# A change to a kernel

A Trainium2 kernel in raw Bass. Each change is traced through the code before it is run; then its result is given, and at the end why.

## The inputs

From the reference program:

~~~python
kernel_name = 'mk_decoder_preln_d1_seqx_r4_b2ba00'
~~~

The reference program's inputs, by name, type and shape:

~~~text
x: float32 [8, 256, 512]
ctx_2048: float32 [8, 256, 512]
mask_Bx1x2048_fk1: float32 [8, 1, 512]
L0_attn_Wq: float32 [2048, 512]
L0_attn_Wk: float32 [2048, 512]
L0_attn_Wv: float32 [2048, 512]
L0_attn_Wg: float32 [2048, 512]
L0_attn_Wo: float32 [512, 2048]
L0_attn_Ws1: float32 [16, 512]
L0_attn_Ws2: float32 [1024, 16]
L0_attn_bs2: float32 [1024]
L0_attn_g_norm_weight: float32 [128]
L0_xattn_Wq: float32 [256, 256]
L0_xattn_bq: float32 [256]
L0_xattn_Wk: float32 [256, 256]
L0_xattn_bk: float32 [256]
L0_xattn_Wv: float32 [256, 256]
L0_xattn_bv: float32 [256]
L0_ffn_weight1: bfloat16 [1408, 512]
L0_ffn_weight2: bfloat16 [1408, 512]
L0_ffn_weight3: bfloat16 [512, 1408]
~~~

## The kernel

This version passes the check below. Parts that the changes do not touch are left out, as marked.

~~~python
from contextlib import ExitStack
import numpy as np
import concourse.bass as bass
from concourse import mybir
F32 = mybir.dt.float32
F32R = mybir.dt.float32r
BF16 = mybir.dt.bfloat16
ALU = mybir.AluOpType
ACT = mybir.ActivationFunctionType
AX_X = mybir.AxisListType.X
B, T, D = 8, 256, 512
N_TOK = B * T
H, DK, M = 16, 128, 64
RANK = 16
P = 128
C = D // P
GROUPS = H // 2
HALVES = 2
HT = N_TOK // HALVES
UT = 512
UNITS = HT // UT
HTILES = HT // P
EPS = 1e-5
CLAMP = 32.0
NEG_ROOT = 1000.0
FF = 1408
FT = FF // P
NFLAT = FF * D // P
BLK = 64
SBLK = 64
NBLK = FF * D // BLK
BPP = NBLK // P
NSB = NBLK // SBLK
SBP = NSB // 2
XH, XD = 16, 16
PARTS = 8
# ... lines 37 to 42 stand in the diff
ESLOTS = 8
LEAD = 2
QUADS = 4 * B
STACK_K = 54
NF4 = (-1.0, -0.6962, -0.5251, -0.3949, -0.2844, -0.1848, -0.0911, 0.0,
       0.0796, 0.1609, 0.2461, 0.3379, 0.4407, 0.5626, 0.723, 1.0)
def to_bf16(a):
    u = np.asarray(a, np.float32).view(np.uint32).astype(np.uint64)
    u = (u + 0x7FFF + ((u >> 16) & 1)) & 0xFFFF0000
    return u.astype(np.uint32).view(np.float32)
def code_book():
    levels = to_bf16(np.array(NF4, np.float32))
    bits = np.arange(0, 0x3F81, dtype=np.uint32)
    pos = (bits << 16).view(np.float32)
    grid = np.concatenate([-pos[::-1], pos[1:]])
    dist = to_bf16(np.abs(grid[:, None] - levels[None, :]).astype(np.float32))
    idx = np.argmin(dist, axis=1)
    assert (np.diff(idx) >= 0).all()
    return levels, [float(grid[idx <= i].max()) for i in range(15)]
def after(eng, sem, value):
    if not (isinstance(value, int) and value <= 0):
        eng.wait_ge(sem, value)
class Scope(ExitStack):
    def __init__(self, nc, tag):
        super().__init__()
        self.nc, self.tag = nc, tag
        nc.disable_value_cache = True
    def sb(self, name, shape, dt=F32):
        return self.enter_context(self.nc.sbuf_tensor(f"{self.tag}_{name}", shape, dt))
    def banks(self, name, n=1):
        return self.enter_context(self.nc.psum_tensor(f"{self.tag}_{name}", [P, n, 512], F32))
# ... lines 74 to 82 left out
def nf4_operation(nc, j, k, w, neg, pos, lev, inv, deq, levels, edges):
# ... lines 84 to 86 left out
    def of_part(scales):
        cols = scales[:, bass.ds(PART // BLK * k, PART // BLK)]
        return cols.rearrange("p (b o) -> p b o", o=1).to_broadcast([P, PART // BLK, BLK])
    def below(tile, n):
        return V.tensor_scalar(tile, w, edges[6 - n], float(levels[6 - n]), ALU.is_le, ALU.mult)
    def above(tile, n):
        return V.tensor_scalar(tile, w, edges[7 + n], float(levels[8 + n]), ALU.is_gt, ALU.mult)
    if j == 0:
        return V.tensor_tensor(by_block(w), by_block(w), of_part(inv), ALU.mult)
    if j == 1:
        return below(neg, 0)
    if j == 2:
        return above(pos, 0)
    if j < 27:
        n, step = (j - 3) // 4 + 1, (j - 3) % 4
        if step == 0:
            return below(lev[:, 0], n)
        if step == 1:
            return above(lev[:, 1], n)
        if step == 2:
            return V.tensor_tensor(neg, neg, lev[:, 0], ALU.min)
        return V.tensor_tensor(pos, pos, lev[:, 1], ALU.max)
    if j == 27:
        return above(lev[:, 0], 7)
    if j == 28:
        return V.tensor_tensor(pos, pos, lev[:, 0], ALU.max)
# ... lines 113 to 119 stand in the diff
        acc = sb("acc", [P, HTILES, D])
        xs = sb("xs", [P, 4, D])
        xh = sb("xh", [P, C, HT], F32R)
        xl = sb("xl", [P, C, HT], F32R)
        stats = sb("stats", [P, 2, 6])
        mv = sb("mv", [P, HTILES, 2])
        vare = sb("vare", [P, HTILES])
        rstd = sb("rstd", [P, HTILES])
        half_neg = sb("half_neg", [P, 8])
        qk_raw, vg_raw = sb("qk_raw", [P, C, 512]), sb("vg_raw", [P, C, 512])
        wo_raw = sb("wo_raw", [P, 2, D])
        wqk_h, wqk_l = sb("wqk_h", [P, C, 512], F32R), sb("wqk_l", [P, C, 512], F32R)
        wvg_h, wvg_l = sb("wvg_h", [P, C, 512], F32R), sb("wvg_l", [P, C, 512], F32R)
        wo_h, wo_l = sb("wo_h", [P, 2, D], F32R), sb("wo_l", [P, 2, D], F32R)
# ... lines 134 to 141 stand in the diff
        ident = sb("ident", [P, P])
        rm = sb("rm", [P, 2, 2, UT])
        qr, kr = sb("qr", [P, 2, UT]), sb("kr", [P, 2, UT])
        v = sb("v", [P, 2, 4, 256])
        gs = sb("gs", [P, 2, 4, 256])
        es, enz = sb("es", [P, 2, 4, P]), sb("enz", [P, 2, 4, P])
        esT = sb("esT", [P, UT])
        aw = sb("aw", [P, 4, 384])
        okn = sb("okn", [P, 4, 2, M])
        prob = sb("prob", [P, 4, 2, M])
        okmax, oksum, okeps = sb("okmax", [P, 8]), sb("oksum", [P, 8]), sb("okeps", [P, 8])
        qvT = sb("qvT", [P, UT])
        sq = sb("sq", [P, 8, P])
        ms, mse, ors = sb("ms", [P, 8]), sb("mse", [P, 8]), sb("ors", [P, 8])
        ogf = sb("ogf", [P, 2, UT])
        ogh, ogl = sb("ogh", [P, 2, UT], F32R), sb("ogl", [P, 2, UT], F32R)
        wt = sb("wt", [P, UNITS, PART], BF16)
        neg, pos = sb("neg", [P, PART], BF16), sb("pos", [P, PART], BF16)
        lev = sb("lev", [P, 2, PART], BF16)
        inv, deq = sb("inv", [P, 3 * BPP]), sb("deq", [P, 3 * BPP], BF16)
        part_sum, mean = sb("part_sum", [P, 3]), sb("mean", [P, 3], BF16)
        qf, qi, smax = sb("qf", [SBP, 3, 2], BF16), sb("qi", [SBP, 3, 2]), sb("smax", [SBP, 3, 2])
        def small(tile, dt):
            cols = xs[0:SBP, tile // 2, 256 * (tile % 2):256 * (tile % 2) + (384 if dt == F32 else 192)]
            cols = cols if dt == F32 else cols.bitcast(BF16)
            return cols.rearrange("p (i a n) -> p i a n", i=3, a=2)
        listed, centred, coded, nearest, rebuilt = small(0, F32), small(2, BF16), small(3, BF16), small(4, F32), small(6, BF16)
        levels, edges = code_book()
        pj = banks("pj", 2)
        ps = banks("ps")
        paw = banks("paw", 2)
        pok = banks("pok")
        po = banks("po", 2)
        (const_in, x_loaded, acc_in, ws2_in, qk_in, vg_in, wo_in, qk_split, vg_split, wo_split, qk_hi, vg_hi, wo_hi,
         stats_done, var_eps, rstd_done, xn_done, xn_trans, xh_done, xl_done,
         ws1_hi, ws1_done, s1_ready, s1_copied, filled,
         s_ready, clipped, es_done, cum_ready, enz_done,
         qk_ready, roped_m, roped, vg_ready, v_done, g_tanh, gs_done,
         a_ready, a_masked, ok_ready, ok_scaled, ok_max, ok_sub, prob_exp, prob_sum, eps_done,
         prob_enz, qvT_ready, qvT_done, esT_ready, esT_done,
         w2_ready, w2_masked, o_ready, squared, ms_eps, ors_done, og_done,
         ogT_ready, ogf_done, ogh_done, ogl_done, y_ready, added, out_done,
         raw_0, raw_1, scaler_done, part_done, summed, inv_done, scale_step, flat_out, flat_in, deq_out, deq_loaded,
         x_first, ident_in_done, const_late, wt_0, wt_1, nf4_step, nf4_stored) = s.sems(
            "const_in x_loaded acc_in ws2_in qk_in vg_in wo_in qk_split vg_split wo_split qk_hi vg_hi wo_hi "
            "stats_done var_eps rstd_done xn_done xn_trans xh_done xl_done "
            "ws1_hi ws1_done s1_ready s1_copied filled "
            "s_ready clipped es_done cum_ready enz_done "
            "qk_ready roped_m roped vg_ready v_done g_tanh gs_done "
            "a_ready a_masked ok_ready ok_scaled ok_max ok_sub prob_exp prob_sum eps_done "
            "prob_enz qvT_ready qvT_done esT_ready esT_done "
            "w2_ready w2_masked o_ready squared ms_eps ors_done og_done "
            "ogT_ready ogf_done ogh_done ogl_done y_ready added out_done "
            "raw_0 raw_1 scaler_done part_done summed inv_done scale_step flat_out flat_in deq_out deq_loaded "
            "x_first ident_in_done const_late wt_0 wt_1 nf4_step nf4_stored")
        part_in = (wt_0, wt_1)
        raw_in = (raw_0, raw_1)
        SCALE_STEPS = 11
        LAST = ALL_UNITS - 1
        def began(n, k):
            return not isinstance(n, int) or n >= k
        def prepared(n):
            return isinstance(n, int) and n + 1 in PREPS
        def last_group(g):
            return isinstance(g, int) and g == ALL_GROUPS - 1
        def units(fori, unit, core, between=lambda half: None):
            for half in range(HALVES):
                n, g = UNITS * GROUPS * half, GROUPS * half
                unit(n, g, 0, None)
                unit(n + 1, g, 1, None)
                unit(n + 2, g + 1, 0, None)
                between(half)
                with fori(g + 1, g + GROUPS - 1) as i:
                    unit(UNITS * i + 1, i, 1, 4 * half + 3)
                    unit(UNITS * i + 2, i + 1, 0, 4 * half + 3)
                unit(n + 15, g + 7, 1, None)
            core(LAST, 1)
        block = s.enter_context(nc.Block())
        @block.sync
        def _(sp):
            def load_x(k):
                after(sp, xn_trans, 4 * k)
                sp.dma_start(xs[:], x_in[k // 2, :, 4 * (k % 2):4 * (k % 2) + 4, :]).then_inc(x_loaded, 16)
            def load_acc(half, p):
                sp.dma_start(acc[:, 4 * p:4 * p + 4, :], x_in[half, :, 4 * p:4 * p + 4, :]).then_inc(acc_in, 16)
            def load_raw(i):
                after(sp, scaler_done, 4 * (i - 1))
                sp.dma_start(acc[:, 4 * (i % 2):4 * (i % 2) + 4, 0:PART // 2].bitcast(BF16),
                             nf4_in[4 * i:4 * i + 4].rearrange("c p n -> p c n")).then_inc(raw_in[i % 2], 16)
            def load_qk(g, w):
                after(sp, qk_split, g)
                sp.dma_start(qk_raw[:], wqk[bass.ds(w, 1)].rearrange("g p c n -> p (g c) n")).then_inc(qk_in, 16)
            def load_vg(g, w):
# ... lines 235 to 244 stand in the diff
            def part(k, c, more):
                sp.wait_ge(nf4_step, NF4_OPS * k + NF4_OPS)
                sp.dma_start(nf4_out[bass.ds(k, 1)].rearrange("k p n -> (k p) n"), wt[:, c]).then_inc(nf4_stored, 16)
                if more:
                    sp.wait_ge(nf4_stored, 16 * k + 16)
                    sp.dma_start(wt[:, c], nf4_in[bass.ds(k + UNITS, 1)].rearrange("k p n -> (k p) n")).then_inc(part_in[c], 16)
            def store(half, p):
                n = UNITS * GROUPS * (half + 1) - UNITS + p
                for tt in range(4):
                    sp.wait_ge(added, 4 * n + tt + 1)
                    sp.dma_start(x1_out[half, :, 4 * p + tt, :], acc[:, 4 * p + tt, :]).then_inc(out_done, 16)
            def replace(p):
                store(0, p)
                sp.wait_ge(out_done, 64 * p + 64)
                load_acc(1, p)
            sp.dma_start(xs[:, 0:2, :], x_in[0, :, 0:2, :]).then_inc(x_first, 16)
            sp.dma_start(xs[:, 2:4, :], x_in[0, :, 2:4, :]).then_inc(x_loaded, 16)
            load_qk(0, 0)
            load_ws2(0, 0)
            load_vg(0, 0)
            load_raw(0)
            load_raw(1)
            load_x(1)
            load_out(0, 0)
            load_qk(1, 1)
            load_vg(1, 1)
            for i in range(2, 6):
# ... lines 272 to 285 stand in the diff
            sp.wait_ge(scale_step, SCALE_STEPS)
            sp.dma_start(deq_dram.rearrange("i (p a b) -> p i a b", p=SBP, a=2), rebuilt).then_inc(deq_out, 16)
            sp.wait_ge(deq_out, 16)
            sp.dma_start(deq[:].rearrange("p (i b) -> p i b", i=3), deq_dram.rearrange("i (p b) -> p i b", p=P)).then_inc(deq_loaded, 16)
            load_x(2)
            load_ws2(2, 2)
            part(0, 0, True)
            load_out(2, 2)
            with sp.Fori(3, GROUPS) as g:
                load_qk(g, g)
                load_vg(g, g)
                part(2 * g - 5, 1, True)
                load_ws2(g, g)
                load_out(g, g)
                part(2 * g - 4, 0, True)
            load_qk(8, 0)
            load_vg(8, 0)
            part(11, 1, True)
            load_ws2(8, 0)
            load_out(8, 0)
            load_qk(9, 1)
            load_x(3)
            load_vg(9, 1)
            replace(0)
            load_ws2(9, 1)
# ... lines 311 to 314 left out
            load_ws2(10, 2)
            part(12, 0, True)
            load_out(10, 2)
            with sp.Fori(11, 15) as g:
# ... lines 319 to 321 left out
                load_ws2(g, g - 8)
# ... lines 323 to 327 left out
            load_ws2(15, 7)
# ... lines 329 to 336 left out
        def _(act):
            def high_x(k):
                for tt in range(4):
                    t0 = UT * (k % 2) + P * tt
# ... lines 341 to 343 left out
            def high_qk(g):
                act.wait_ge(qk_in, 16 * (g + 1))
                after(act, qk_ready, 4 * UNITS * g)
                nc.scalar.activation(wqk_h[:], qk_raw[:], ACT.Copy).then_inc(qk_hi, 1)
            def high_vg(g):
                act.wait_ge(vg_in, 16 * (g + 1))
                after(act, vg_ready, 4 * UNITS * g)
                nc.scalar.activation(wvg_h[:], vg_raw[:], ACT.Copy).then_inc(vg_hi, 1)
            def high_wo(g):
                if isinstance(g, int) and g == 0:
                    act.wait_ge(const_late, 48)
                act.wait_ge(wo_in, 16 * (g + 1))
                after(act, y_ready, 4 * UNITS * g)
# ... lines 357 to 359 left out
            def gate(n, p, tt):
                act.wait_ge(vg_ready, 4 * n + tt + 1)
                if began(n, 2):
# ... lines 363 to 368 left out
            def turned_es(m):
                act.wait_ge(esT_ready, m + 1)
                after(act, w2_ready, 4 * m)
                nc.scalar.activation(esT[:], ps[:, 0, :], ACT.Copy).then_inc(esT_done, 1)
            def turned_qv(m):
                act.wait_ge(qvT_ready, m + 1)
                nc.scalar.activation(qvT[:], pok[:, 0, :], ACT.Copy).then_inc(qvT_done, 1)
# ... lines 376 to 389 left out
            def unit(n, g, p, k0):
                m, l = n - 1, n - 2
                if began(n, 2):
# ... lines 393 to 395 left out
                act.wait_ge(clipped, n + 1)
                nc.scalar.activation(es[:, p], es[:, p], ACT.Exp).then_inc(es_done, 1)
                if began(n, 1):
# ... lines 399 to 404 left out
                if began(n, 1):
# ... lines 406 to 411 left out
                if prepared(n):
                    high_x(PREPS[n + 1])
# ... lines 414 to 420 left out
            act.dma_start(ident[:], ident_in).then_inc(ident_in_done, 16)
            act.dma_start(ws1r[:], ws1).then_inc(const_in, 16)
            act.dma_start(rope[:], tables).then_inc(const_in, 16)
            act.dma_start(tri[:], masks[:, 1, 0:256].rearrange("p (a b) -> p a b", a=2)).then_inc(const_late, 16)
            act.dma_start(mask[:], masks[:, 0:2, :]).then_inc(const_late, 16)
            act.dma_start(gn[:], gnorm).then_inc(const_late, 16)
# ... lines 427 to 432 left out
        def _(pool):
# ... lines 434 to 453 left out
            def below_max(m):
# ... lines 455 to 457 left out
                nc.gpsimd.tensor_tensor(prob[:].rearrange("p t h m -> p (t h) m"), okn[:].rearrange("p t h m -> p (t h) m"),
                                        okmax[:].rearrange("p (a o) -> p a o", o=1).to_broadcast([P, 8, M]),
# ... lines 460 to 471 left out
            def unit(n, g, p, k0):
                m = n - 1
                if began(n, 2):
# ... lines 475 to 477 left out
                if began(n, 1):
# ... lines 479 to 481 left out
                if prepared(n):
                    inverse_roots(PREPS[n + 1])
# ... lines 484 to 486 left out
                if began(n, 1):
# ... lines 488 to 497 left out
            nc.gpsimd.memset(s1x[:], 1.0).then_inc(filled, 1)
# ... lines 499 to 505 left out
        def _(dve):
            def variances(k):
                if k:
                    dve.wait_ge(x_loaded, 16 * k + 16)
                for tt in range(4):
                    if k == 0 and tt in (0, 2):
                        dve.wait_ge((x_first, x_loaded)[tt // 2], 16)
                    i, seen = 4 * (k % 2) + tt, 2 * (4 * k + tt)
                    nc.vector.bn_stats(stats[:, tt % 2, :], xs[:, tt, :]).then_inc(stats_done, 1)
                    dve.wait_ge(stats_done, seen + 1)
                    nc.vector.bn_aggr(mv[:, i, :], stats[:, tt % 2, :]).then_inc(stats_done, 1)
                    dve.wait_ge(stats_done, seen + 2)
                    nc.vector.tensor_scalar(vare[:, i:i + 1], mv[:, i, 1:2], EPS, None, ALU.add).then_inc(var_eps, 1)
            def normalised(k):
                for tt in range(4):
                    i = 4 * (k % 2) + tt
                    dve.wait_ge(rstd_done, 4 * k + tt + 1)
                    nc.vector.tensor_scalar(xs[:, tt, :], xs[:, tt, :], mv[:, i, 0:1], rstd[:, i:i + 1],
                                            ALU.subtract, ALU.mult).then_inc(xn_done, 1)
            def low_x(k):
                for tt in range(4):
                    t0 = UT * (k % 2) + P * tt
                    dve.wait_ge(xh_done, 4 * k + tt + 1)
                    nc.vector.tensor_tensor(xl[:, :, t0:t0 + P], pj[:, tt % 2, :].rearrange("p (c t) -> p c t", c=C),
                                            xh[:, :, t0:t0 + P].bitcast(F32), ALU.subtract).then_inc(xl_done, 1)
            def scores_in(k):
# ... lines 532 to 540 stand in the diff
                                        ALU.min, ALU.max).then_inc(clipped, 1)
            def rotate(n, j):
                dve.wait_ge(qk_ready, 4 * n + j + 1)
                if j == 0:
                    after(dve, roped, 4 * n)
                if j == 2:
                    dve.wait_ge(roped, 4 * n + 2)
                turned = rm[:, j % 2].rearrange("p s (b t) -> p s b t", b=2)
                pb = pj[:, j % 2, :].rearrange("p (s b t) -> p s b t", s=1, b=2).to_broadcast([P, 2, 2, 256])
                table = rope[:].rearrange("p s (b t) -> p s b t", b=1).to_broadcast([P, 2, 2, 256])
                nc.vector.tensor_tensor(turned, pb, table, ALU.mult).then_inc(roped_m, 1)
            def inverse_sums(n, p):
                dve.wait_ge(cum_ready, n + 1)
                if began(n, 2):
                    dve.wait_ge(prob_enz, n - 1)
                nc.vector.reciprocal(enz[:, p], ps[:, 0, :].rearrange("p (t m) -> p t m", t=4)).then_inc(enz_done, 1)
            def a_evac(n, i):
                dve.wait_ge(a_ready, 4 * n + i + 1)
                after(dve, o_ready, 2 * n)
                nc.vector.tensor_tensor(aw[:, i, :], paw[:, i % 2, 0:384], mask[:, 0, :], ALU.mult).then_inc(a_masked, 1)
            def ok_chain(m, pm):
                dve.wait_ge(ok_ready, m + 1)
                dve.wait_ge(enz_done, m + 1)
                after(dve, qvT_ready, m)
                nc.vector.tensor_tensor(okn[:].rearrange("p t h m -> p t (h m)"),
                                        pok[:, 0, :].rearrange("p (t m) -> p t m", t=4), enz[:, pm],
                                        ALU.mult).then_inc(ok_scaled, 1)
                dve.wait_ge(ok_scaled, m + 1)
# ... lines 569 to 579 left out
            def w2_evac(m, i):
                dve.wait_ge(w2_ready, 4 * m + i + 1)
                nc.vector.tensor_tensor(aw[:, i, :], paw[:, i % 2, 0:384], mask[:, 1, :], ALU.mult).then_inc(w2_masked, 1)
# ... lines 583 to 649 left out
            def unit(n, g, p, k0):
                m, pm, l = n - 1, 1 - p, n - 2
                if isinstance(n, int) and n in (2, UNITS * GROUPS + 2):
# ... lines 653 to 655 left out
                if began(n, 2):
                    add_out(l, p, (0, 1))
                nf4(n, p, k0, 0)
                if began(n, 1):
                    ok_chain(m, pm)
                rotate(n, 1)
                if began(n, 1):
                    ok_sum(m)
                if began(n, 2):
                    add_out(l, p, (2, 3))
                if began(n, 1):
                    ok_eps(m)
                nf4(n, p, k0, 1)
                if prepared(n):
                    variances(PREPS[n + 1])
                rotate(n, 2)
                nf4(n, p, k0, 2)
                if isinstance(n, int) and n < 2:
                    scalers((3 * n, 3 * n + 1))
                rotate(n, 3)
                if isinstance(n, int) and n == 2:
                    rebuilt_scalers()
                if began(n, 1):
# ... lines 679 to 682 left out
                if began(n, 1):
                    w2_evac(m, 2)
                    w2_evac(m, 3)
                if isinstance(n, int) and n < 2:
                    scalers((3 * n + 2,))
                inverse_sums(n, p)
                if began(n, 1):
# ... lines 690 to 692 left out
                if began(n, 1):
# ... lines 694 to 698 left out
                if prepared(n):
                    normalised(PREPS[n + 1])
                if isinstance(n, int) and n == 1:
# ... lines 702 to 705 left out
                if prepared(n):
                    low_x(PREPS[n + 1])
                    scores_in(PREPS[n + 1])
# ... lines 709 to 726 left out
                    dve.wait_ge(deq_loaded, 16)
            units(dve.Fori, unit, core, scales_loaded)
        @block.tensor
        def _(pe):
            mm = nc.tensor.matmul
            def transposes_x(k, n, tiles):
                for tt in tiles:
                    pe.wait_ge(xn_done, 4 * k + tt + 1)
                    if tt < 2:
                        after(pe, gs_done, 4 * (n - 1) + 3 + tt)
                    else:
                        pe.wait_ge(xl_done, 4 * k + tt - 1)
                    for c in range(C):
                        last = nc.tensor.transpose(pj[:, tt % 2, c * P:(c + 1) * P], xs[:, tt, c * P:(c + 1) * P], ident[:])
                    last.then_inc(xn_trans, 1)
            def project_s1(k, n):
                pe.wait_ge(xl_done, 4 * k + 4)
                pe.wait_ge(ws1_done, 1)
                after(pe, enz_done, n)
                t0, i = UT * (k % 2), 0
                for wa, xa in ((ws1_h, xh), (ws1_l, xh), (ws1_h, xl)):
                    for c in range(C):
                        last = mm(ps[0:RANK, 0, :], wa[:, c, :], xa[:, c, t0:t0 + UT], start=i == 0, stop=i == 11)
                        i += 1
# ... lines 751 to 764 stand in the diff
                pe.wait_ge(es_done, n + 1)
                after(pe, esT_done, n)
                for b in range(2):
                    c0, c1 = 2 * b * P, (2 * b + 1) * P
                    mm(ps[:, 0, c0:c0 + P], tri[:, 0, :], es[:, p, 2 * b, :], start=True, stop=True)
                    mm(ps[:, 0, c1:c1 + P], tri[:, 1, :], es[:, p, 2 * b, :], start=True, stop=False)
                    last = mm(ps[:, 0, c1:c1 + P], tri[:, 0, :], es[:, p, 2 * b + 1, :], start=False, stop=True)
                last.then_inc(cum_ready, 1)
            def project_qk(n, g, p, j):
                if j == 0:
                    pe.wait_ge(qk_split, g + 1)
                if j < 2:
                    if isinstance(n, int) and n in PREPS:
                        pe.wait_ge(xl_done, 4 * PREPS[n] + 3 + j)
                    else:
                        pe.wait_ge(gs_done, 4 * (n - 1) + 3 + j)
                else:
                    pe.wait_ge(roped_m, 4 * n + j - 1)
                k = 0
                for wa, xa in ((wqk_h, xh), (wqk_l, xh), (wqk_h, xl)):
                    for c in range(C):
                        last = mm(pj[:, j % 2, :], wa[:, c, j * P:(j + 1) * P], xa[:, c, p * UT:(p + 1) * UT],
                                  start=k == 0, stop=k == 11)
                        k += 1
                last.then_inc(qk_ready, 1)
            def project_vg(n, g, p, tt):
# ... lines 791 to 796 left out
                t0 = p * UT + tt * P
                k = 0
                for xa, wa in ((xh, wvg_h), (xh, wvg_l), (xl, wvg_h)):
                    for c in range(C):
                        last = mm(pj[:, tt % 2, :], xa[:, c, t0:t0 + P], wa[:, c, :], start=k == 0, stop=k == 11)
                        k += 1
                last.then_inc(vg_ready, 1)
            def scores(n, b):
                if b == 0:
                    pe.wait_ge(roped, 4 * n + 4)
                    after(pe, w2_masked, 4 * n)
                else:
                    pe.wait_ge(a_masked, 4 * n + 2)
                t0 = b * 256
                for col, k0, q0, width in ((0, t0, t0, 256), (256, t0 + P, t0 + P, P)):
                    for half in range(2):
                        for h in range(2):
                            z = slice(64 * h, 64 * h + 64)
                            last = mm(paw[:, h, col:col + width], kr[z, half, k0:k0 + P], qr[z, half, q0:q0 + width],
                                      start=half == 0, stop=half == 1)
                            if col and half:
                                last.then_inc(a_ready, 1)
            def causal(out, lhs, right, b):
                mm(out(0), lhs[:, 0:P], right(2 * b), start=True, stop=True)
                mm(out(1), lhs[:, P:2 * P], right(2 * b), start=True, stop=False)
                return mm(out(1), lhs[:, 2 * P:3 * P], right(2 * b + 1), start=False, stop=True)
            def ok(m, pm):
                after(pe, qvT_done, m)
                for i in range(4):
                    b, h = i // 2, i % 2
                    pe.wait_ge(a_masked, 4 * m + i + 1)
                    last = causal(lambda t: pok[:, 0, (2 * b + t) * P + h * M:(2 * b + t) * P + (h + 1) * M],
                                  aw[:, i, :], lambda t: es[:, pm, t, h * M:(h + 1) * M], b)
                last.then_inc(ok_ready, 1)
            def transposes_es(m, pm):
                if isinstance(m, int) and m == LAST:
                    pe.wait_ge(enz_done, m + 1)
                else:
                    pe.wait_ge(clipped, m + 2)
                for tt in range(4):
                    last = nc.tensor.transpose(ps[:, 0, tt * P:(tt + 1) * P], es[:, pm, tt, :], ident[:])
                last.then_inc(esT_ready, 1)
            def transposes_qv(m):
                pe.wait_ge(prob_enz, m + 1)
                for tt in range(4):
                    last = nc.tensor.transpose(pok[:, 0, tt * P:(tt + 1) * P],
                                               okn[:, tt].rearrange("p h m -> p (h m)"), ident[:])
                last.then_inc(qvT_ready, 1)
            def weights2(m, i):
                b, h = i // 2, i % 2
                if i == 0:
                    pe.wait_ge(esT_done, m + 1)
                    pe.wait_ge(qvT_done, m + 1)
                if i < 2:
                    pe.wait_ge(a_masked, 4 * m + 3 + i)
                else:
                    pe.wait_ge(w2_masked, 4 * m + i - 1)
                t0, r = b * 256, slice(h * M, (h + 1) * M)
                mm(paw[:, i % 2, 0:256], esT[r, t0:t0 + P], qvT[r, t0:t0 + 256], start=True, stop=True)
                mm(paw[:, i % 2, 256:384], esT[r, t0 + P:t0 + 256], qvT[r, t0 + P:t0 + 256],
                   start=True, stop=True).then_inc(w2_ready, 1)
            def sum_scalers():
                pe.wait_ge(part_done, 1)
                pe.wait_ge(added, 4)
                mm(po[:, 0, 0:3], tri[:, 1, :], part_sum[:], start=True, stop=True).then_inc(summed, 1)
            def outputs(m, pm, b):
                if isinstance(m, int) and m == 1:
# ... lines 864 to 879 left out
            def project_out(l, g, tiles):
                pe.wait_ge(wo_split, g + 1)
                for tt in tiles:
# ... lines 883 to 887 left out
                    for h in range(2):
                        for oa, wa in ((ogh, wo_h), (ogh, wo_l), (ogl, wo_h)):
                            last = mm(po[:, tt % 2, :], oa[:, h, tt * P:(tt + 1) * P], wa[:, h, :], start=k == 0, stop=k == 5)
                            k += 1
                    last.then_inc(y_ready, 1)
            def unit(n, g, p, k0):
# ... lines 894 to 896 left out
                if began(n, 2):
                    project_out(l, g - 1, (0, 1))
                if began(n, 1):
                    ok(m, pm)
                project_qk(n, g, p, 1)
                if began(n, 2):
                    project_out(l, g - 1, (2, 3))
                if began(n, 1):
                    transposes_es(m, pm)
                project_qk(n, g, p, 2)
                if began(n, 1):
                    transposes_qv(m)
                if isinstance(n, int) and n == 2:
                    sum_scalers()
                project_qk(n, g, p, 3)
                if began(n, 1):
# ... lines 913 to 915 left out
                if began(n, 1):
# ... lines 917 to 919 left out
                if began(n, 1):
# ... lines 921 to 927 left out
                if prepared(n):
                    transposes_x(PREPS[n + 1], n + 1, (0, 1))
                if began(n, 1):
                    out_transposes(m, pm)
                if prepared(n):
                    transposes_x(PREPS[n + 1], n + 1, (2, 3))
                    project_s1(PREPS[n + 1], n + 1)
# ... lines 935 to 951 left out
def cross_attention(nc, x1_in, ctx_in, mask_in, mask_cols, mask_all, wq, wk, wv, bqk, bv, ident_in,
                    split_dram, rows_dram, max_dram, x2_out, third, bv_t, w_raw, w_flat):
    with Scope(nc, "x") as s:
        sb, banks = s.sb, s.banks
# ... lines 956 to 973 left out
        sums, att = sb("sums", [P, 2, 512]), sb("att", [P, 2, 512])
# ... lines 975 to 978 left out
        pd, pm, pa, pp = banks("pd", 3), banks("pm", 3), banks("pa"), banks("pp")
# ... lines 980 to 994 left out
        x_in = (x_in_0, x_in_1, x_in_2, x_in_3)
# ... lines 996 to 1005 left out
        def fill_stack(dma, b, w, e, seg, hp, sem):
            z = slice(64 * e + 16 * seg, 64 * e + 16 * seg + 16)
# ... lines 1008 to 1010 left out
        EARLY, LATE, WHOLE = slice(0, 2), slice(2, 8), slice(0, 8)
        @block.sync
        def _(sp):
            def load_x(b):
                after(sp, x2_stored, 32 * (b - 3))
                sp.dma_start(xt[:, b % 4], x1_in[b].rearrange("t p d -> p t d")).then_inc(x_in[b % 4], 16)
                sp.dma_start(mb[:, b % 4], mask_in[b:b + 1, :].to_broadcast([P, 512])).then_inc(x_in[b % 4], 16)
# ... lines 1018 to 1024 left out
            sp.dma_start(ident[:], ident_in).then_inc(const_in, 16)
# ... lines 1026 to 1029 left out
            def put_part(b, w, part):
                n = slice(2 * w, 2 * w + 2)
# ... lines 1032 to 1049 left out
            def rows(u):
# ... lines 1051 to 1094 left out
            rows(0)
# ... lines 1096 to 1098 left out
            for t in range(QUADS):
                b = t // 4
                for q in range(4):
# ... lines 1102 to 1105 left out
                    if q == 1 and t + 1 < QUADS:
                        rows(t + 1)
# ... lines 1108 to 1230 left out
        def _(dve):
            def norm_stats(b):
                dve.wait_ge(x_in[b % 4], 32 * (b // 4) + 32)
# ... lines 1234 to 1344 left out
        def _(pe):
            mm = nc.tensor.matmul
# ... lines 1347 to 1349 left out
            def project(b, j):
# ... lines 1351 to 1356 left out
                if j < 4:
                    w, src = ((wq_t, xn), (wk_t, cx))[j // 2]
                    for c in range(2):
                        last = mm(dst[:, 0, :], w[:, c, (j % 2) * P:(j % 2 + 1) * P], src[:, c, :], start=c == 0, stop=c == 1)
                else:
                    for k in range(2):
                        q = 2 * (j - 4) + k
                        for c in range(2):
                            last = mm(dst[:, 0, k * 256:(k + 1) * 256], cx[:, c, q * P:(q + 1) * P], wv_t[:, c, :],
                                      start=c == 0, stop=c == 1)
                last.then_inc(pp_ready, 1)
            def row_scores(u, q, i):
# ... lines 1369 to 1375 left out
                z = slice(64 * e, 64 * e + STACK_K - 1)
                mm(pm[:, k % 3, :], Q[b % 3][z, hp, q * P:(q + 1) * P], K[b % 3][z, hp, :], start=True, stop=True).then_inc(pm_ready, 1)
# ... lines 1378 to 1381 left out
            def dot(t, q, i):
# ... lines 1383 to 1387 left out
                z = slice(64 * e, 64 * e + STACK_K)
                mm(pd[:, n % 3, :], K[b % 3][z, hp, q * P:(q + 1) * P], Q[b % 3][z, hp, :], start=True, stop=True).then_inc(dot_ready, 1)
            def weighted(t, q):
# ... lines 1391 to 1398 left out
                for i in range(4):
                    k = 16 * t + 4 * q + i
                    pe.wait_ge(exp_done, k + 1)
                    last = mm(pa[32 * i:32 * i + 32, 0, :], vx[:, b % 3, q, head(t, i)].rearrange("p d k -> p (d k)"),
# ... lines 1403 to 1432 left out
def feed_forward(nc, x2_in, raw, ident_in, identb_in, out):
    G = N_TOK // 512
    with Scope(nc, "f") as s:
        sb, banks = s.sb, s.banks
# ... lines 1437 to 1445 left out
        pa, pb, po, pt = banks("pa", 2), banks("pb", 2), banks("po", 2), banks("pt", 2)
        (const_in, w_ready, taken_act, taken_dve, filled, x_in, r_in, stat, aggr, eps_done, rstd_done, xn_done,
         t_ready, xh_done, xl_done, a_ready, b_ready, sil_done, hf_done, hh_done, hl_done,
         y_ready, y_done, stored, carried) = s.sems(
            "const_in w_ready taken_act taken_dve filled x_in r_in stat aggr eps_done rstd_done xn_done "
# ... lines 1451 to 1455 left out
        for i, w in enumerate((w1, w2)):
            for r in range(FT):
                TILES.append((i, [(slice(r * D + c * P, r * D + (c + 1) * P)) for c in range(C)],
                              w[:, :, r * P:(r + 1) * P]))
        for r in range(FT):
            TILES.append((2, [slice(q * FF + r, q * FF + r + (P - 1) * FT + 1, FT) for q in range(4)],
                          w3[:, r, :].rearrange("p (d q) -> p q d", q=4)))
        @block.sync
        def _(sp):
            sp.dma_start(identb[:], identb_in).then_inc(const_in, 16)
            sp.dma_start(ident[:], ident_in).then_inc(const_in, 16)
            def load_x(g):
                after(sp, xn_done, 4 * g)
                sp.dma_start(xt[:], x2_in[bass.ds(g, 1)].rearrange("g t p d -> p (g t) d")).then_inc(x_in, 16)
            load_x(0)
            def step(g, more):
# ... lines 1472 to 1474 left out
                sp.dma_start(xr[:], x2_in[bass.ds(g, 1)].rearrange("g t p d -> p (g t) d")).then_inc(r_in, 16)
                for tt in range(4):
                    sp.wait_ge(y_done, 4 * g + tt + 1)
                    sp.dma_start(out[bass.ds(g, 1), tt].rearrange("g p d -> (g p) d"), xr[:, tt, :]).then_inc(stored, 16)
# ... lines 1479 to 1541 left out
        def _(dve):
            V = nc.vector
            def norm_stats(g):
                dve.wait_ge(x_in, 16 * g + 16)
# ... lines 1546 to 1615 left out
        def _(pe):
            mm = nc.tensor.matmul
# ... lines 1618 to 1636 left out
            def step(g, more):
                pe.wait_ge(xl_done, 4 * g + 4)
                for f in range(FT):
                    n = FT * g + f
                    for w, bank, ready, freed in ((w1, pa, a_ready, sil_done), (w2, pb, b_ready, hf_done)):
# ... lines 1642 to 1645 left out
                        for k, x in enumerate((xh, xl)):
                            for c in range(C):
                                last = mm(bank[:, f % 2, :], w[:, c, f * P:(f + 1) * P], x[:, c, :],
# ... lines 1649 to 1653 left out
                for tt in range(4):
                    pe.wait_ge(hl_done, FT * g + FT)
                    if tt >= 2:
                        pe.wait_ge(y_done, 4 * g + tt - 1)
                    else:
                        after(pe, y_done, 4 * g)
                    for k, h in enumerate((hh, hl)):
                        for f in range(FT):
                            last = mm(po[:, tt % 2, :], h[:, f, tt * P:(tt + 1) * P], w3[:, f, :],
                                      start=k + f == 0, stop=k * FT + f == 2 * FT - 1)
                    last.then_inc(y_ready, 1)
                    if tt == 0 and more:
                        transpose_x(g + 1, 2)
                        transpose_x(g + 1, 3)
            step(0, True)
            with pe.Fori(1, G - 1) as g:
                step(g, True)
            step(G - 1, False)
    clear(nc, s.used)
def decoder(nc, a, out):
    x1 = nc.dram_tensor("x1_scratch", [B, 2, P, D], F32).ap()
    x2 = nc.dram_tensor("x2_scratch", [B, 2, P, D], F32).ap()
    parts = nc.dram_tensor("parts_scratch", [2, 2, P, 2, 512], F32).ap()
    rows = nc.dram_tensor("rows_scratch", [B, 11, 512], F32).ap()
    maxima = nc.dram_tensor("maxima_scratch", [2, 16, P], F32).ap()
# ... lines 1679 to 1685 stand in the diff
        with Scope(nc, "x") as passing:
            third = [passing.sb(n, [P, XH // 2, 512], F32R) for n in ("Q2", "K2")]
            bv_t = passing.sb("bv", [P, 256])
        w_raw = kept.sb("raw", [P, 3, NFLAT], BF16)
        cross_attention(nc, x1, a["ctx"], a["mask"], a["maskc"], a["mask"], a["wq"], a["wk"], a["wv"], a["bqk"], a["bv"],
                        a["ident"], parts, rows, maxima, x2, third, bv_t, w_raw, weights)
        feed_forward(nc, x2.rearrange("(g b) t p d -> g (b t) p d", b=2), w_raw, a["ident"], a["identb"],
                     out.rearrange("(g b) (t p) d -> g (b t) p d", b=2, p=P))
def lay_out(i):
    c = np.ascontiguousarray
    def halves(w):
        return w.reshape(GROUPS, 2, 2, DK // 2, C, P).transpose(0, 5, 4, 2, 1, 3).reshape(GROUPS, P, C, 2, P)
    def heads(w):
        return w.reshape(GROUPS, 2, P, C, P).transpose(0, 4, 3, 1, 2)
    def paired(w):
        return w.reshape(XH // 4, 2, 2, XD, -1).transpose(1, 2, 3, 0, 4).reshape(256, -1)
    pos = np.arange(T, dtype=np.float32)
    freq = (1.0 / np.float32(10000.0) ** (np.arange(0, DK, 2, dtype=np.float32) / np.float32(DK))).astype(np.float32)
    ang = (pos[None, :] * freq[:, None]).astype(np.float32)
    cos, sin = np.cos(ang), np.sin(ang)
    tables = np.stack([np.concatenate([cos, cos]), np.concatenate([sin, sin])], axis=1).astype(np.float32)
    tri = np.triu(np.ones((P, P), np.float32))
    causal = np.concatenate([tri, np.ones((P, P), np.float32), tri], axis=1)
    return {
        "x": c(i["x"].reshape(HALVES, HTILES, P, D).transpose(0, 2, 1, 3)),
        "wqk": c(np.concatenate([halves(i["L0_attn_Wq"]), halves(i["L0_attn_Wk"])], axis=3).reshape(GROUPS, P, C, 512)),
        "wvg": c(np.concatenate([heads(i["L0_attn_Wv"]), heads(i["L0_attn_Wg"])], axis=3).reshape(GROUPS, P, C, 512)),
# ... lines 1713 to 1720 stand in the diff
               .transpose(0, 2, 1, 3).reshape(3 * PARTS, P, PART)),
        "identb": np.eye(P).astype(i["L0_ffn_weight1"].dtype),
        "ctx": c(i["ctx_2048"].reshape(B, 2, P, D).transpose(0, 2, 1, 3)),
        "mask": c(i["mask_Bx1x2048_fk1"].reshape(B, D)),
        "maskc": c(i["mask_Bx1x2048_fk1"].reshape(B, 4, P).transpose(2, 0, 1)),
        "wq": c(paired(i["L0_xattn_Wq"]).reshape(256, 2, P).transpose(2, 1, 0)),
        "wk": c(paired(i["L0_xattn_Wk"]).reshape(256, 2, P).transpose(2, 1, 0)),
        "wv": c(i["L0_xattn_Wv"].reshape(256, 2, P).transpose(2, 1, 0)),
        "bqk": c(np.concatenate([paired(i["L0_xattn_bq"]).reshape(2, P), paired(i["L0_xattn_bk"]).reshape(2, P)]).transpose(1, 0)),
        "bv": c(i["L0_xattn_bv"].reshape(1, 256)),
        "ident": np.eye(P, dtype=np.float32),
    }
def kernel(**inputs):
    import concourse.bacc as bacc
    from concourse.bass_utils import run_bass_kernel_spmd
    arrays = lay_out(inputs)
    nc = bacc.Bacc("TRN2", target_bir_lowering=False, num_devices=1)
    aps = {n: nc.dram_tensor(f"in_{n}", a.shape, mybir.dt.from_np(a.dtype), kind="ExternalInput").ap()
           for n, a in arrays.items()}
    out = nc.dram_tensor("out", [B, T, D], F32, kind="ExternalOutput").ap()
    decoder(nc, aps, out)
    r = run_bass_kernel_spmd(nc, [{f"in_{n}": a for n, a in arrays.items()}], core_ids=[0])
    return r.results[0]["out"]
~~~

## The check

Each version is built for the chip and then run in the instruction-level simulator with its race detector on. The run must end, and the outputs must be finite and agree with the reference within bounds. A version can fail by a data race, a semaphore race, a deadlock, NaN or inf, wrong values, a read of memory that it has not written, or a refusal by the build. The simulator fills memory that was never written with NaN and refuses most reads of bytes that still belong to an earlier tile. The race detector takes semaphore waits and drains, with what follows from them, as order. Queue order serves between TensorE's matmuls and transposes, except in the row-tile case below; on another engine it does not order a compute instruction's write after an earlier compute instruction's read, whatever the distance. It also counts as data races, when nothing orders them, two engines on one PSUM bank and 32-partition quadrant, reads included; two matmuls from different row tiles of one tiling mode into one bank and quadrant; and two Pool instructions in which different Q7 cores both read or both write the same 16 partitions, the cores being counted from each operand's start partition. A wait on an engine's compute instruction covers its earlier compute instructions. Most reads of SBUF or PSUM bytes last written under another tensor's name are refused, padding included.

## Change 1, to the kernel above

~~~diff
--- before.py
+++ after.py
@@ -37,6 +37,7 @@
 PART = NFLAT // PARTS
 NF4_PLACES = ((4, 6, 5, 4, 6, 6), (5, 7, 6, 0, 6, 7))
 NF4_OPS = 31
+STRIPS = 96 + RANK + 1
 PREPS = {0: 0, 1: 1, 16: 2, 17: 3}
 ALL_GROUPS = HALVES * GROUPS
 ALL_UNITS = UNITS * ALL_GROUPS
@@ -113,7 +114,7 @@
     if j == 29:
         return V.tensor_tensor(neg, neg, pos, ALU.add)
     return V.tensor_tensor(by_block(w), by_block(neg), of_part(deq), ALU.mult)
-def self_attention(nc, x_in, wqk, wvg, wo, gnorm, ws1, ws2, bs2, tables, masks, ident_in, x1_out,
+def self_attention(nc, x_in, wqk, wvg, wo, gnorm, ws1, ws2, tables, masks, ident_in, x1_out,
                    nf4_in, scaler_dram, deq_dram, nf4_out):
     with Scope(nc, "a") as s:
         sb, banks = s.sb, s.banks
@@ -134,8 +135,8 @@
         gn = sb("gn", [P, 1])
         ws1r = sb("ws1r", [P, C, RANK])
         ws1_h, ws1_l = sb("ws1_h", [P, C, RANK], F32R), sb("ws1_l", [P, C, RANK], F32R)
-        ws2x = sb("ws2x", [32 + RANK + 1, 2 * M])
-        s1x = sb("s1x", [32 + RANK + 1, UT])
+        ws2x = sb("ws2x", [STRIPS, 2 * M])
+        s1x = sb("s1x", [STRIPS, UNITS, P])
         rope = sb("rope", [P, 2, 256])
         mask = sb("mask", [P, 2, 384])
         tri = sb("tri", [P, 2, P])
@@ -235,10 +236,9 @@
                 after(sp, vg_split, g)
                 sp.dma_start(vg_raw[:], wvg[bass.ds(w, 1)].rearrange("g p c n -> p (g c) n")).then_inc(vg_in, 16)
             def load_ws2(g, w):
-                after(sp, s_ready, UNITS * g)
-                for r in (0, 32):
-                    sp.dma_start(ws2x[r:r + RANK, :], ws2[bass.ds(w, 1)].rearrange("g r n -> r (g n)")).then_inc(ws2_in, 16)
-                    sp.dma_start(ws2x[r + RANK:r + RANK + 1, :], bs2[bass.ds(w, 1), :]).then_inc(ws2_in, 16)
+                after(sp, s_ready, 4 * UNITS * g)
+                for r in range(0, P, 32):
+                    sp.dma_start(ws2x[r:r + RANK + 1, :], ws2[bass.ds(w, 1)].rearrange("g r n -> r (g n)")).then_inc(ws2_in, 16)
             def load_out(g, w):
                 after(sp, wo_split, g)
                 sp.dma_start(wo_raw[:], wo[bass.ds(w, 1)].rearrange("g p c n -> p (g c) n")).then_inc(wo_in, 16)
@@ -272,14 +272,14 @@
                 load_raw(i)
             sp.wait_ge(scaler_done, 24)
             sp.dma_start(scaler_dram.rearrange("i (p b) -> p i b", p=P), inv[:].rearrange("p (i b) -> p i b", i=3)).then_inc(flat_out, 16)
-            load_acc(0, 0)
-            load_acc(0, 1)
             sp.wait_ge(flat_out, 16)
             sp.wait_ge(xn_trans, 8)
             sp.dma_start(listed, scaler_dram.rearrange("i (p a b) -> p i a b", p=SBP, a=2)).then_inc(flat_in, 16)
+            load_ws2(1, 1)
+            load_acc(0, 0)
+            load_acc(0, 1)
             for c in range(UNITS):
                 sp.dma_start(wt[:, c], nf4_in[c]).then_inc(part_in[c], 16)
-            load_ws2(1, 1)
             load_out(1, 1)
             load_qk(2, 2)
             load_vg(2, 2)
@@ -532,9 +532,10 @@
                 p = k % 2
                 dve.wait_ge(s1_ready, k + 1)
                 dve.wait_ge(filled, 2)
-                nc.vector.tensor_copy(s1x[32 * p:32 * p + RANK, :], ps[0:RANK, 0, :]).then_inc(s1_copied, 1)
+                for tt in range(4):
+                    nc.vector.tensor_copy(s1x[32 * tt:32 * tt + RANK, p, :], ps[0:RANK, 0, tt * P:(tt + 1) * P]).then_inc(s1_copied, 1)
             def clip(n, p):
-                dve.wait_ge(s_ready, n + 1)
+                dve.wait_ge(s_ready, 4 * n + 4)
                 if began(n, 2):
                     dve.wait_ge(esT_ready, n - 1)
                 nc.vector.tensor_scalar(es[:, p], ps[:, 0, :].rearrange("p (t m) -> p t m", t=4), CLAMP, -CLAMP,
@@ -751,14 +752,12 @@
                 last.then_inc(s1_ready, 1)
             def project_s(n, g, p):
                 if isinstance(n, int) and n in PREPS:
-                    pe.wait_ge(s1_copied, PREPS[n] + 1)
+                    pe.wait_ge(s1_copied, 4 * PREPS[n] + 4)
                 pe.wait_ge(ws2_in, 64 * (g + 1))
                 after(pe, enz_done, n)
-                rows = slice(32 * p, 32 * p + RANK + 1)
                 for tt in range(4):
-                    last = mm(ps[:, 0, tt * P:(tt + 1) * P], s1x[rows, tt * P:(tt + 1) * P],
-                              ws2x[rows, :], start=True, stop=True)
-                last.then_inc(s_ready, 1)
+                    rows = slice(32 * tt, 32 * tt + RANK + 1)
+                    mm(ps[:, 0, tt * P:(tt + 1) * P], s1x[rows, p, :], ws2x[rows, :], start=True, stop=True).then_inc(s_ready, 1)
             def cumsum(n, p):
                 if isinstance(n, int) and n == 0:
                     pe.wait_ge(const_late, 48)
@@ -1679,7 +1678,7 @@
     scalers = nc.dram_tensor("scalers_scratch", [3, NBLK], F32).ap()
     rebuilt = nc.dram_tensor("rebuilt_scratch", [3, NBLK], BF16).ap()
     weights = nc.dram_tensor("weights_scratch", [3 * PARTS, P, PART], BF16).ap()
-    self_attention(nc, a["x"], a["wqk"], a["wvg"], a["wo"], a["gnorm"], a["ws1"], a["ws2"], a["bs2"],
+    self_attention(nc, a["x"], a["wqk"], a["wvg"], a["wo"], a["gnorm"], a["ws1"], a["ws2"],
                    a["tables"], a["masks"], a["ident"],
                    x1.rearrange("(h b) t p d -> h p (b t) d", h=HALVES), a["w"], scalers, rebuilt, weights)
     with Scope(nc, "w") as kept:
@@ -1713,8 +1712,8 @@
         "wo": c(i["L0_attn_Wo"].reshape(D, GROUPS, 2, P).transpose(1, 3, 2, 0)),
         "gnorm": c(i["L0_attn_g_norm_weight"].reshape(P, 1)),
         "ws1": c(i["L0_attn_Ws1"].reshape(RANK, C, P).transpose(2, 1, 0)),
-        "ws2": c(i["L0_attn_Ws2"].reshape(GROUPS, 2 * M, RANK).transpose(0, 2, 1)),
-        "bs2": c(i["L0_attn_bs2"].reshape(GROUPS, 2 * M)),
+        "ws2": c(np.concatenate([i["L0_attn_Ws2"].reshape(GROUPS, 2 * M, RANK).transpose(0, 2, 1),
+                                 i["L0_attn_bs2"].reshape(GROUPS, 1, 2 * M)], axis=1)),
         "tables": tables,
         "masks": np.stack([causal * np.float32(DK ** -0.5), causal], axis=1).astype(np.float32),
         "w": c(np.stack([i[f"L0_ffn_weight{n}"].reshape(P, PARTS, PART) for n in (1, 2, 3)])
~~~

### Trace

**1. The diff, hunk by hunk.**
- `STRIPS = 96 + RANK + 1`, which is 113.
- `self_attention` loses its `bs2` argument.
- `ws2x` goes from 49 to 113 partitions. `s1x` goes from `[49, 512]` to `[113, 2, 128]`.
- `load_ws2` becomes four DMAs of 17 rows at partitions 0, 32, 64, 96, and waits on `s_ready` at `4 * UNITS * g`.
- `load_ws2(1, 1)` moves ahead of both `load_acc` calls and the two `wt` loads.
- `scores_in` becomes four copies, one per `tt`, into strip `32 * tt`, with four increments of `s1_copied`. `clip` waits `4 * n + 4`.
- `project_s` runs each `tt` from its own strip into `ps`, with an increment of `s_ready` per matmul.
- The call site drops `bs2`, and `lay_out` joins it to `ws2` as row 16.

**2. Shapes and names.** `ws2` is now `[8, 17, 128]`, and the view `"g r n -> r (g n)"` of one group is `[17, 128]`, matching `ws2x[r:r + RANK + 1, :]`. The last strip ends at 96 + 17 = 113, the tensor's edge. `RANK` is defined above `STRIPS`. Signature and call both lack `bs2`. Per partition `s1x` shrinks from 2048 to 1024 bytes, so space cannot be the trouble.

**3. Are all the operand bytes written first?** `nc.gpsimd.memset(s1x[:], 1.0)` covers 113 partitions, and `dve.wait_ge(filled, 2)` precedes the copies. Rows 16, 48, 80 and 112 keep 1.0, the multiplier of the bias row. Rows 0–15 of each strip come from `s1x[32 * tt:32 * tt + RANK, p, :]`. For k = 0 the four copies take ps columns 0–127, 128–255, 256–383 and 384–511. Every row that `project_s` reads has a writer. The second increment of `filled` lies in omitted lines; the wait itself is unchanged.

**4. Semaphore counts.** `ws2_in` gains 4 × 16 = 64 per group, as before, which meets `pe.wait_ge(ws2_in, 64 * (g + 1))`. `s_ready` gains 4 per unit: `clip` for n = 0 waits 4, for n = 1 waits 8, for n = 31 waits 128. `load_ws2(1, 1)` waits 8, both units of group 0; `load_ws2(15, 7)` waits 120, the end of unit 29. `s1_copied` reaches 4, 8, 12, 16 for k = 0 to 3, matching `4 * PREPS[n] + 4`. The printed counts agree.

**5. Could the moved `load_ws2(1, 1)` deadlock SP?** It needs `s_ready` 8, produced in unit 1. That unit needs the prepared x block 1 (`load_x(1)` is issued far earlier) and the weights of group 0. The queue has already passed `scaler_done` 24, whose last step, `scalers((3 * n + 2,))` at n = 1, stands late in unit 1 on DVE, after `rotate(1, 3)`. `acc` is first needed by `add_out`, guarded by `began(n, 2)`. No cycle through the later `load_acc` shows.

**6. Overwrites of `s1x` and `ws2x`.** k = 2 is prepared in unit 15 and rewrites column block p = 0, last read by `project_s` of unit 14. The copies wait `s1_ready`, incremented by a later PE compute instruction, and a wait on an engine's compute instruction covers its earlier compute instructions. k = 3 rewrites p = 1 in unit 16, after unit 15's reads, in the same way. For `ws2x` the DMA waits for the last matmul of the old group.

**7. Legality of the new operands.** Strips begin at 0, 32, 64 and 96, the row starts that the Trainium skill's TensorE page allows. Both operands use the same `rows` slice, so stationary and moving agree. A DVE copy from PSUM partition 0 to SBUF partition 96 has one input, so the two-SBUF-input rule does not apply.

**8. What orders the four matmuls in `project_s`?** The old slice was `rows = slice(32 * p, 32 * p + RANK + 1)`: all four `tt` of a unit used one row tile, so queue order served. The new line is `rows = slice(32 * tt, 32 * tt + RANK + 1)`. At n = 0, p = 0:
- tt = 0: rows 0–16, row tile 0, into `ps[:, 0, 0:128]`.
- tt = 1: rows 32–48, row tile 32, into `ps[:, 0, 128:256]`.
- tt = 2: rows 64–80, row tile 64, into `ps[:, 0, 256:384]`.
- tt = 3: rows 96–112, row tile 96, into `ps[:, 0, 384:512]`.

`ps = banks("ps")` is one bank of 512 fp32 columns. The stationary operand `s1x[rows, p, :]` has 128 columns, so each output covers 128 partitions, all four quadrants. Four row tiles of one tiling mode thus write the same bank and quadrants. Disjoint columns do not help: the Trainium skill's PSUM page says different row tiles may not access one bank at the same time, with software responsible for synchronising them, and reports collisions or wrong sums.

**9. Does a wait stand between them?** The loop body is `rows = ...` and one `mm(...).then_inc(s_ready, 1)`. The waits on `s1_copied`, `ws2_in` and `enz_done` all stand before the loop. PE does not wait on `s_ready` inside the loop; `clip` and SP are its printed waiters. An increment alone orders nothing on PE. Same-queue order is precisely what does not serve across row tiles, so the pair tt = 0, tt = 1 is unordered already in unit 0.

**10. Other row-tiled code, for comparison.** `scores` uses `z` of 64h but writes `paw[:, h, ...]`, a bank per row tile. `weights2` uses rows h * M and writes `paw[:, i % 2]`, again a bank each, with later reuse behind `w2_masked`. Only `project_s` sends several row tiles into one bank. The following `cumsum` waits on `es_done`, which follows `clip`, so it is separated.

**11. Weighing.** Counts, shapes, initial values and the moved load hold. The fault is in `project_s`: unordered writes from row tiles 0, 32, 64, 96 into the single `ps` bank. It occurs in every unit, starting with the first, and rests on no particular schedule. Values could even come out right; the forecast is that the race detector reports a PSUM bank conflict between two of these matmuls.

Verdict before the run: it fails with a data race (chance of passing: 4 in 100).

### Result

The version failed with a data race.

~~~text
PsumBankConflict: PSUM bank conflict (core 0): PE WRITE(a_ps) and the earlier PE WRITE(a_ps) both use PSUM bank 2, partitions 0-31, and nothing orders them: the earlier instruction is PE instruction #41 and engine PE is only synchronized with PE instructions through #28. PSUM collision: two Tensor Engine matmuls from different row tiles (stationary operands at SBUF partitions 0 and 32, tiling mode 32x128) write the same PSUM bank quadrant (partitions 0-127 and 0-127) without ordering. The PE array runs different row tiles of one tiling mode concurrently; on trn2 this is NRT error 1004 (PSUM_COLLISION) at 4 or more fp32 columns per matmul and silently wrong sums at 1-2 columns.
Prior Instruction I-5855 :  PE Matmult wait:S[a_ws2_in]>=64 out=[dt.float32@a_ps_set:[[512, 128], [1, 128]]] in=[dt.float32@a_ws2x_set:[[128, 17], [1, 128]], dt.float32@a_s1x_set:[[256, 17], [1, 128]]] start_tensor_calc=True stop_tensor_calc=True tile_size=(32, 128) tile_position=(0, 0)  update:S[a_s_ready]++1
Current Instruction I-5856 :  PE Matmult out=[dt.float32@a_ps_set+128:[[512, 128], [1, 128]]] in=[dt.float32@a_ws2x_set+4096:[[128, 17], [1, 128]], dt.float32@a_s1x_set+8192:[[256, 17], [1, 128]]] start_tensor_calc=True stop_tensor_calc=True tile_size=(32, 128) tile_position=(32, 0)  update:S[a_s_ready]++1
~~~

## Trying a fix

Steps 8 and 9 found it: I-5855 and I-5856 are tt = 0 and 1 of `project_s`, at `tile_position` (0, 0) and (32, 0), both in `a_ps`. All eight PSUM banks are allocated, so each matmul must wait for its predecessor's `s_ready`.

~~~diff
--- before.py
+++ after.py
@@ -757,4 +757,6 @@
                 after(pe, enz_done, n)
                 for tt in range(4):
+                    if tt:
+                        pe.wait_ge(s_ready, 4 * n + tt)
                     rows = slice(32 * tt, 32 * tt + RANK + 1)
                     mm(ps[:, 0, tt * P:(tt + 1) * P], s1x[rows, p, :], ws2x[rows, :], start=True, stop=True).then_inc(s_ready, 1)
~~~

Before matmul tt, `s_ready` has counted 4 per earlier unit plus tt here, so waiting for `4 * n + tt` completes every earlier row tile's write. The first matmul of the next unit already follows through `enz_done`. Each wait needs only an earlier PE matmul, so no deadlock arises, and totals for `clip` and SP stay the same. The remaining risk is a fault hidden behind the first, perhaps in the moved loads or omitted lines. Chance of passing: 88 in 100.

The patched version passed the check.

The run confirms that waiting on `s_ready` between the four matmuls cures the fault in the simulator; the patched version was not run on a chip. It keeps the strips, the joined bias row and the moved load, and gives up any overlap of the four row tiles.

The cause's "must wait" is too strong: an allocated bank can be reused behind waits, so this order is one cure among others.

## Why change 1 failed

The deciding rule is in the Trainium skill's PSUM page: different row tiles of one tiling mode may not write one bank and quadrant at the same time, even at disjoint columns, and software has to order them. Before the change, `rows = slice(32 * p, 32 * p + RANK + 1)` kept a unit's four matmuls in one row tile, where queue order served.

A chip would meet the fault too: the page measures error 1004 on trn2 at four or more fp32 columns, and these matmuls have 128. The failing version was not run on a chip here.

The trace in hindsight. Step 8 decided it, and step 9 closed the search for an ordering wait; both hold, and the message confirms tt = 0 against tt = 1 in unit 0.

Step 5's "`acc` is first needed by `add_out`" holds only for what `load_acc` brings: `load_raw` already lands in `acc`, and SP waits for `scaler_done` 24 before `load_acc`.

Recounted: 4 × 16 = 64 for `ws2_in`, 4 × 31 + 4 = 128 for `clip`, 4 × 2 × 15 = 120 for `load_ws2(15, 7)`, and 2 × 128 × 4 = 1024 bytes for `s1x`.

Step 3 left the second increment of `filled` to omitted lines. Step 10's "Only `project_s`" is too broad: it passes over `row_scores` and `dot`, whose rows start at `64 * e` and which write banks in rotation, `pm[:, k % 3, :]` and `pd[:, n % 3, :]`; the lines before those matmuls are omitted, and the change does not touch them.

The failing run stopped too early to settle steps 4 to 6. The patched version keeps the counts, strips and moved `load_ws2(1, 1)` and passes, so these three hold in the simulator.

To carry over. When a change spreads matmuls over several row strips of the stationary operand, check that no two of those row tiles, in one tiling mode, write the same PSUM bank and quadrant without a wait or an explicit drain between them that covers the earlier write. Disjoint columns and queue order are not enough.
